# A change to a kernel

A Trainium2 kernel in raw Bass. Each change is traced through the code before it is run; then its result is given, and at the end why.

## The inputs

From the reference program:

~~~python
kernel_name = 'mk_sandwich_d1_jaxref_r8_1482c4'
_drawn_inputs = setup_inputs
def setup_inputs(seed: int=0):
    np.random.seed(seed)
    _w = jnp.asarray
    def _L0_attn_setup():
        import jax, jax.numpy as jnp
        import numpy as np
        B, N, E = (2, 256, 256)
        H, D = (16, 128)
        BASE = 10000.0
        def rope(t, offset=0):
            d = t.shape[-1]
            pos = jnp.arange(t.shape[1], dtype=jnp.float32) + offset
            inv = BASE ** (-jnp.arange(0, d, 2, dtype=jnp.float32) / d)
            ang = pos[:, None] * inv[None, :]
            cos = jnp.cos(ang)[None, :, None, :]
            sin = jnp.sin(ang)[None, :, None, :]
            t1, t2 = (t[..., :d // 2], t[..., d // 2:])
            return jnp.concatenate([t1 * cos - t2 * sin, t2 * cos + t1 * sin], axis=-1)
        key = jax.random.key(seed)
        ks = jax.random.split(key, 6)
        s = lambda k, shape, fan: jax.random.normal(k, shape, jnp.float32) / np.sqrt(fan)
        return {'x': jax.random.normal(ks[0], (B, N, E), jnp.float32), 'Wq': s(ks[1], (H * D, E), E), 'Wkv': s(ks[2], (2 * D, E), E), 'Wkvh': s(ks[3], (2 * H, E), E), 'Wg': s(ks[4], (2 * H, E), E), 'Wout': s(ks[5], (E, H * D), H * D)}
    _L0_attn_in = _L0_attn_setup()
    def _L0_ffn_setup():
        import jax, jax.numpy as jnp
        import numpy as np
        GROUP_SIZE = 64
        def ternary_quant(w_fp32, g=GROUP_SIZE):
            w = w_fp32.astype(jnp.bfloat16)
            w_g = w.reshape(-1, g)
            scale = jnp.clip(jnp.mean(jnp.abs(w_g), axis=-1, keepdims=True), 1e-08, None)
            q = jnp.clip(jnp.round(w_g / scale), -1, 1)
            w_hat = (q * scale).reshape(w.shape)
            return w + jax.lax.stop_gradient(w_hat - w)
        def rms_norm(x):
            eps = jnp.finfo(x.dtype).eps.astype(jnp.float32)
            xf = x.astype(jnp.float32)
            inv = jax.lax.rsqrt(jnp.mean(xf * xf, axis=-1, keepdims=True) + eps)
            return (xf * inv).astype(x.dtype)
        key = jax.random.key(seed)
        k1, k2, k3 = jax.random.split(key, 3)
        B, S, D = (2, 256, 256)
        H = 4 * D
        x = jax.random.normal(k1, (B, S, D), dtype=jnp.float32).astype(jnp.bfloat16)
        w_gate_up = jax.random.normal(k2, (2 * H, D), dtype=jnp.float32) * 0.02
        w_proj = jax.random.normal(k3, (D, H), dtype=jnp.float32) * 0.02
        return {'x': x, 'w_gate_up': w_gate_up, 'w_proj': w_proj}
    _L0_ffn_in = _L0_ffn_setup()
    _d = {'L0_attn_x': _L0_attn_in['x'], 'L0_attn_Wq': _L0_attn_in['Wq'], 'L0_attn_Wkv': _L0_attn_in['Wkv'], 'L0_attn_Wkvh': _L0_attn_in['Wkvh'], 'L0_attn_Wg': _L0_attn_in['Wg'], 'L0_attn_Wout': _L0_attn_in['Wout'], 'L0_ffn_w_gate_up': _L0_ffn_in['w_gate_up'], 'L0_ffn_w_proj': _L0_ffn_in['w_proj']}
    _x0 = _d['L0_attn_x']
    _d['L0_attn_x'] = jax.random.normal(jax.random.fold_in(jax.random.key(seed), 1), (16, 256, 256), dtype=_x0.dtype)
    del _x0
    return _d
def setup_inputs(seed=0):
    import zlib
    import numpy as np
    out = dict(_drawn_inputs(seed))
    spreads = {}
    factors = {}
    for name, (base, spread) in spreads.items():
        noise = np.random.default_rng([zlib.crc32(name.encode()), seed]).standard_normal(out[name].shape)
        drawn = base * np.exp(spread * noise) if base else spread * noise
        out[name] = jnp.asarray(drawn.astype(out[name].dtype))
    for name, factor in factors.items():
        out[name] = (out[name] * factor).astype(out[name].dtype)
    return out
~~~

## The kernel

This version passes the check below. Parts that the changes do not touch are left out, as marked.

~~~python
from contextlib import ExitStack
import numpy as np
import concourse.bass as bass
from concourse import mybir
F32 = mybir.dt.float32
F32R = mybir.dt.float32r
BF16 = mybir.dt.bfloat16
ACT = mybir.ActivationFunctionType
ALU = mybir.AluOpType
AX = mybir.AxisListType
P = 128
BATCH, N, E = 16, 256, 256
H, D = 16, 128
FF = 4 * E
GROUP = 64
LN_EPS = 1e-5
RMS_EPS = float(np.finfo(np.float32).eps)
ROPE_BASE = 10000.0
NT = N // P
ET = E // P
TILES = BATCH * NT
HP = 2
PAIRS = H // HP
STEPS = BATCH * PAIRS
FT = FF // P
MASKED = -1e30
ARENA = 15360
LAG = dict(project=0, cos=0, swap=0, key=0, rope=1, score=1, softmax=2, turn=3, value=4, out=5)
# ... lines 29 to 35 stand in the diff
             store=6, values=6, values_hi=7, values_lo=7, vh_late=7)
TAIL = dict(copy=5, stats=7, invert=9, norm_a=11, norm_b=12, add=14)
TAIL_LAST = dict(copy=5, stats=6, invert=6, norm_a=7, norm_b=7, add=7)
FLAG = dict(stats=0, norm=1, turn=1, up=2, sum=3, down=3, z=3, out=4)
FDRAIN = FLAG["out"]
FLEAD = 8
UNIT0 = dict(stats=-4, invert=-3, norm_a=-2, norm_b=-1, turn=0, split=0, split_lo=1, up=PAIRS + 1, multiply=PAIRS + 2)
FSTART = PAIRS + 1
FC = 2
WSTEP = dict(cast=5, sum=6, scale=7, above=9, below=10, decide=14, sign=16, change=17, finish=18, turn=23, copy=23,
             store_chunk=23, next_load=13)
CHUNKS = 6
ROUND = 2 * PAIRS
ROWS_STEP = 1
KH_LEAD = 2
PLACE_DVE = {PAIRS - 6: 0, PAIRS - 4: 1, PAIRS - 2: 2, PAIRS: 3}
PLACE_POOL = {PAIRS: 4, PAIRS + 1: 5}
def sandwich_kernel(nc, x, wq, wkv, wkvh, wg, wout, wgu, wproj, rope, out):
    ctx = ExitStack()
    with ctx:
        def sb(name, shape, dt=F32):
            return ctx.enter_context(nc.sbuf_tensor(name, shape, dt))
        def sem(name):
            return ctx.enter_context(nc.semaphore(name))
        X = sb("X", [P, TILES, E])
        wq_hi = sb("wq_hi", [P, ET, H, D], F32R)
        wq_lo = sb("wq_lo", [P, ET, H, D], F32R)
        wkv_hi = sb("wkv_hi", [P, ET, 2 * D], F32R)
        wkv_lo = sb("wkv_lo", [P, ET, 2 * D], F32R)
# ... lines 65 to 69 left out
        ident = sb("ident", [P, P])
# ... lines 71 to 75 left out
        moved = sb("moved", [P, NT * E])
# ... lines 77 to 79 left out
        vals_hi = [sb(f"vals_hi{i}", [P, NT, D], F32R) for i in range(2)]
        vals_lo = [sb(f"vals_lo{i}", [P, NT, D], F32R) for i in range(2)]
# ... lines 82 to 114 left out
        v_flat = carve(N)
        coef = carve(N)
# ... lines 117 to 179 left out
        x2_minus, x2_bias = small3[:, 40:42], small3[:, 42:44]
        z_minus, z_bias = small3[:, 44:46], small3[:, 46:48]
        minus_one = small3[:, 48:50]
        rows_dram = nc.dram_tensor("w_rows", [CHUNKS + 1, P, FF], F32, kind="Internal").ap()
        tern_dram = nc.dram_tensor("w_tern_t", [CHUNKS, P, FF // 2], F32, kind="Internal").ap()
        kh_dram = nc.dram_tensor("kh_rows", [BATCH, H, N], F32, kind="Internal").ap()
        psum = ctx.enter_context(nc.psum_tensor("psum", [P, 8, 512], F32))
        bank = [psum[:, i, :] for i in range(8)]
        Q_BANK, O_BANK, Y_BANK, F_BANK = bank[0], bank[5], bank[6], bank[7]
        S_BANK, PT_BANK = bank[1:3], bank[3:5]
        Z_BANK = [bank[4], bank[6]]
        heads = lambda ap, n: ap.rearrange("p (h n) -> p h n", n=n)
        by_rows = lambda rows, t: rows.rearrange("p t e -> p (t e)").rearrange("p (b k t c) -> p t k b c", b=4, k=ET, t=NT)[:, t]
        by_blocks = lambda x_tile: x_tile.rearrange("p (k b c) -> p k b c", k=ET, b=4)
        moved_in = moved[:, :].rearrange("p (a g c) -> p g a c", a=4, c=P // 4)
        turned_out = F_BANK.rearrange("p (g q a) -> p g a q", a=4, q=P // 4)
        consts = sem("consts")
        zeroed = sem("zeroed")
        tables_in = sem("tables_in")
        x_first, x_second, x_half, x_rest = (sem(f"x_{k}") for k in ("first", "second", "half", "rest"))
        w_in = {k: sem(f"w_in_{k}") for k in ("q0", "q1", "kv", "hg", "o")}
        w_turned, w_hi_done, w_lo_done = sem("w_turned"), sem("w_hi_done"), sem("w_lo_done")
        ln1_stats, ln1_aggr, ln1_eps, ln1_inv, ln1_biased, ln1_done = (
            sem(f"ln1_{k}") for k in ("stats", "aggr", "eps", "inv", "biased", "done"))
        xt_turned, xt_hi_done, xt_lo_done = sem("xt_turned"), sem("xt_hi_done"), sem("xt_lo_done")
        x_moved = sem("x_moved")
        kg_ready, k_swapped, k_cos_done, k_sin_done, k_ready = (
            sem(k) for k in ("kg_ready", "k_swapped", "k_cos_done", "k_sin_done", "k_ready"))
        gate_exp, gate_one, decay_done, coef_done, kvw_done, cum_done = (
# ... lines 209 to 215 stand in the diff
        ln2_done, x1_done = sem("ln2_done"), sem("x1_done")
        ln1_neg, ln2_neg = sem("ln1_neg"), sem("ln2_neg")
        last_lo_done = sem("last_lo_done")
        q_ready, q_swapped, q_cosined, q_sined, q_roped = (
            sem(k) for k in ("q_ready", "q_swapped", "q_cosined", "q_sined", "q_roped"))
        kh_in = [sem(f"kh_in{i}") for i in range(4)]
        k_scaled = sem("k_scaled")
        s_ready, s_max, p_exp, p_inv, p_ready = (
            sem(k) for k in ("s_ready", "s_max", "p_exp", "p_inv", "p_ready"))
        pt_ready, pt_hi_done, pt_lo_done, o_ready, o_hi_done, o_lo_done, y_added = (
            sem(k) for k in ("pt_ready", "pt_hi_done", "pt_lo_done", "o_ready", "o_hi_done", "o_lo_done", "y_added"))
        wt_rows, wt_in, wt_stored, wt_back = (sem(f"wt_{k}") for k in ("rows", "in", "stored", "back"))
        wt_cast, wt_summed, wt_scaled, wt_above, wt_compared, wt_decided, wt_signed, wt_changed, wt_done, wt_turned, wt_copied = (
            sem(f"wt_{k}") for k in ("cast", "summed", "scaled", "above", "compared", "decided", "signed", "changed", "done",
                                     "turned", "copied"))
        wgu_placed, wpr_placed = sem("wgu_placed"), sem("wpr_placed")
        x2_moved = sem("x2_moved")
        x2_stats, x2_aggr, x2_eps, x2_neg, x2_inv, x2_biased, x2_norm, x2_turned, x2_hi_done, x2_lo_done = (
            sem(f"x2_{k}") for k in ("stats", "aggr", "eps", "neg", "inv", "biased", "norm", "turned", "hi_done",
                                     "lo_done"))
        gate_ready, up_ready, gate_silu, h_ready, h_squared, ht_hi_done, ht_lo_done = (
            sem(k) for k in ("gate_ready", "up_ready", "gate_silu", "h_ready", "h_squared", "ht_hi_done", "ht_lo_done"))
        h_added, h_summed, sum_ready, z_floored, z_ready = (
            sem(k) for k in ("h_added", "h_summed", "sum_ready", "z_floored", "z_ready"))
        z_stats, z_aggr, z_eps, z_neg, z_inv, z_biased, z_norm, res_done = (
            sem(k) for k in ("z_stats", "z_aggr", "z_eps", "z_neg", "z_inv", "z_biased", "z_norm", "res_done"))
        tile_done = sem("tile_done")
        stored = [sem(f"stored{i}") for i in range(2)]
        block = ctx.enter_context(nc.Block())
        def at_least(eng, s, value):
            if not (isinstance(value, int) and value <= 0):
                eng.wait_ge(s, value)
# ... lines 248 to 252 left out
        def front_at(g0, s, stage):
            if g0 == 0 and FIRST.get(stage) == s:
                return PAIRS
            if g0 + 2 * PAIRS < STEPS and AHEAD.get(stage) == s:
                return g0 + 2 * PAIRS
            if 0 < g0 and g0 + PAIRS < STEPS and FRONT.get(stage) == s:
                return g0 + PAIRS
# ... lines 260 to 273 left out
        def chunks_done(c0, of=1):
# ... lines 275 to 311 left out
        FIRST_BANK = S_BANK[1]
# ... lines 313 to 334 left out
        def _(sp):
# ... lines 336 to 358 left out
                g = g0 + p
                if isinstance(g, int) and not g < STEPS:
                    return
                row = kh_flat[bass.ds(address(g * (H * N // PAIRS)), HP * N)]
                at_least(sp, k_scaled, g - 3)
                if p % PAIRS == 0:
                    sp.wait_ge(kh_stored, g * (16 // PAIRS) + 16)
                elif is_first(g, -1):
                    sp.wait_ge(kh_stored, 16)
                sp.dma_start(kh_all[p % 4], row.rearrange("(h n) -> h n", n=N).partition_broadcast(P))\
                  .then_inc(kh_in[p % 4], 16)
            def spread_blocks(rows, landed):
                flat = rows.rearrange("p t e -> p (t e)")
                for b in range(4):
                    sp.dma_start(moved[b * 32:(b + 1) * 32, :].rearrange("q (a g) -> q a g", a=4),
                                 flat[:, b * P:(b + 1) * P]).then_inc(landed, 16)
            def batch(g0, par, steps):
                for s in range(steps):
                    if isinstance(g0, int) and g0 == STEPS - PAIRS and s == 0:
                        sp.wait_ge(wt_in, 16 + 16 * CHUNKS)
                        sp.wait_ge(wt_stored, 16 + 16 * CHUNKS)
                        for c in range(CHUNKS):
                            sp.dma_start(w_final[c], tern_dram[c]).then_inc(wt_back, 16)
                    c0 = front_at(g0, s, "store")
                    if c0 is not None:
                        store_kh(c0, 1 - par)
                    if not is_first(g0, s) and not is_first(g0, s - 1):
                        spread_kh(g0, s + KH_LEAD)
                    c0 = front_at(g0, s, "move")
# ... lines 388 to 394 stand in the diff
                        if c < CHUNKS - ET:
                            o = o.rearrange("p (t e) -> p t e", e=E)
                        sp.dma_start(o, i_).then_inc(wt_rows, 16)
                    if isinstance(g0, int) and g0 == 0 and s == PAIRS - 1:
                        sp.wait_ge(w_turned, len(turns))
                        sp.dma_start(w_stage.rearrange("p (t e) -> p t e", e=E), gu_rows[0]).then_inc(wt_in, 16)
                        sp.dma_start(X[:, half:TILES, :], tile_rows[:, half:TILES, :]).then_inc(x_rest, 16)
                    c0 = chunk_at(g0, s, "next_load")
                    if c0 is not None:
                        rows = rows_flat[bass.ds(address(c0 * (P * FF // ROUND) + P * FF // 2), P * FF)]
                        sp.wait_ge(wt_rows, 16 * CHUNKS)
                        sp.dma_start(w_stage, rows.rearrange("(p f) -> p f", f=FF)).then_inc(wt_in, 16)
                    c0 = chunk_at(g0, s, "store_chunk")
                    if c0 is not None:
                        rows = tern_flat[bass.ds(address(c0 * (P * FF // 2 // ROUND) - P * FF // 4), P * FF // 2)]
                        sp.wait_ge(wt_copied, chunks_done(c0) + ROUND)
                        sp.dma_start(rows.rearrange("(p f) -> p f", f=FF // 2), w_turned_bf).then_inc(wt_stored, 16)
            store_kh(0, 0)
            for p in range(1, KH_LEAD + 2):
                spread_kh(0, p)
            sp.dma_start(X[:, 2 * NT:half, :], tile_rows[:, 2 * NT:half, :]).then_inc(x_half, 16)
            over_batches(sp, batch)
            out_rows = out.rearrange("b (t p) e -> p (b t) e", p=P)
            def move_x2(u):
                sp.wait_ge(x2_norm, u * NT + NT)
                sp.wait_ge(x2_turned, u)
                spread_blocks(x2_rows(u, u % 2), x2_moved)
            for u in range(1, 4):
                move_x2(u)
# ... lines 424 to 436 left out
        def _(pool):
            nc.gpsimd.memset(minus_half[:, :], -0.5).then_inc(zeroed, 1)
            nc.gpsimd.memset(ident[:, :], 0.0).then_inc(zeroed, 1)
# ... lines 440 to 444 left out
            for m in (ident, ident_bf):
# ... lines 446 to 593 left out
            def batch(g0, par, steps):
                for s in range(steps):
# ... lines 596 to 607 left out
                    c0 = front_at(g0, s, "invert")
# ... lines 609 to 613 left out
                    c0 = front_at(g0, s, "key_sin")
                    if c0 is not None:
                        key_sin(c0)
                    c0 = front_at(g0, s, "key_rope")
# ... lines 618 to 636 left out
        def _(pe):
            def three_passes(o, pairs_hi_lo, start=True, stop=True, skip=False):
                passes = [ab for ah, al, bh, bl in pairs_hi_lo for ab in ((ah, bh), (ah, bl), (al, bh))]
                for i, (a, b) in enumerate(passes):
                    last = nc.tensor.matmul(o, a, b, start=start and i == 0, stop=stop and i == len(passes) - 1,
                                            skip_group_check=skip)
                return last
            def keep_busy(b, count):
                for _ in range(count):
                    nc.tensor.transpose(b[:, 0:P], ident[:, :], ident[:, :])
            def turn_weight(i):
# ... lines 648 to 662 left out
                else:
                    blocks = [(b[:, (j * ET + t) * P:(j * ET + t + 1) * P],
                               stage_o[:, t, (what[1] + j) * D:(what[1] + j + 1) * D])
                              for j in range(2) for t in range(ET)]
                for o, i_ in blocks:
                    n = i_.shape[0]
                    last = nc.tensor.transpose(o, i_, ident[0:n, 0:n])
                last.then_inc(w_turned, 1)
            def turn_x(c0, par):
                at_least(pe, vh_copied, c0)
                if c0 == 0:
                    for t in range(NT):
                        pe.wait_ge(ln1_done, (t + 1) * (PAIRS // NT))
                        for k in range(ET):
                            last = nc.tensor.transpose(FIRST_BANK[:, k * N + t * P:k * N + (t + 1) * P],
                                                       xn[:, t, k * P:(k + 1) * P], ident[:, :])
                    last.then_inc(xt_turned, PAIRS)
                    return
                pe.wait_ge(ln1_done, c0 + PAIRS)
                for k in range(ET):
                    for t in range(NT):
                        last = nc.tensor.transpose(F_BANK[:, k * N + t * P:k * N + (t + 1) * P],
                                                   xn[:, t, k * P:(k + 1) * P], ident[:, :])
                last.then_inc(xt_turned, PAIRS)
            def project_keys(c0, par):
                pe.wait_ge(xt_lo_done, c0 + PAIRS)
                xs = [(xt_hi[par][:, k, :], xt_lo[par][:, k, :]) for k in range(ET)]
                three_passes(F_BANK[:, 0:N], [(wkv_hi[:, k, 0:D], wkv_lo[:, k, 0:D], *xs[k]) for k in range(ET)])
                three_passes(F_BANK[:, N:2 * N], [(whg_hi[:, k, :], whg_lo[:, k, :], *xs[k]) for k in range(ET)])\
                    .then_inc(kg_ready, PAIRS)
            def first_keys():
                halves = ((F_BANK[:, 0:N], wkv_hi, wkv_lo, slice(0, D)), (F_BANK[:, N:2 * N], whg_hi, whg_lo, slice(0, P)))
                pe.wait_ge(w_lo_done, 2)
                pe.wait_ge(xt_hi_done, PAIRS)
                for i, (o, hi, lo, c) in enumerate(halves):
                    for k in range(ET):
                        nc.tensor.matmul(o, hi[:, k, c], xt_hi[0][:, k, :], start=i == 0 and k == 0, stop=False,
                                         skip_group_check=True)
                        nc.tensor.matmul(o, lo[:, k, c], xt_hi[0][:, k, :], start=False, stop=False, skip_group_check=True)
                pe.wait_ge(xt_lo_done, PAIRS)
                for o, hi, _, c in halves:
                    for k in range(ET):
                        last = nc.tensor.matmul(o, hi[:, k, c], xt_lo[0][:, k, :], start=False, stop=k == ET - 1,
                                                skip_group_check=True)
                last.then_inc(kg_ready, PAIRS)
            def project_values(c0, par):
                if c0 > 0:
                    pe.wait_ge(cum_done, c0 + PAIRS)
                b = F_BANK if c0 else FIRST_BANK
                for t in range(NT):
                    last = three_passes(b[:, t * D:(t + 1) * D], [
                        (xt_hi[par][:, k, t * P:(t + 1) * P], xt_lo[par][:, k, t * P:(t + 1) * P],
                         wkv_hi[:, k, D:2 * D], wkv_lo[:, k, D:2 * D]) for k in range(ET)])
                last.then_inc(v_ready, PAIRS)
            def make_values(c0, par):
                pe.wait_ge(cum_done, c0 + PAIRS)
                three_passes(F_BANK[:, 0:N], [(wkv_hi[:, k, D:2 * D], wkv_lo[:, k, D:2 * D], xt_hi[par][:, k, :],
                                               xt_lo[par][:, k, :]) for k in range(ET)]).then_inc(v_made, PAIRS)
            def turn_values(c0, par):
                pe.wait_ge(v_taken, c0 - PAIRS)
                for t in range(NT):
# ... lines 724 to 732 stand in the diff
                for t in range(NT):
                    last = nc.tensor.transpose(F_BANK[:, t * 2 * H:(t + 1) * 2 * H], kv_cum[par][0:2 * H, t * P:(t + 1) * P],
                                               ident[0:2 * H, 0:2 * H])
                last.then_inc(vh_turned, PAIRS)
            def spread_first():
                pe.wait_ge(cum_done, PAIRS)
                for j in range(HP):
                    last = nc.tensor.matmul(S_BANK[0][:, j * N:(j + 1) * N], ident[0:2 * H, j:j + 1].to_broadcast([2 * H, P]),
                                            kv_cum[0][0:2 * H, :], start=True, stop=True, skip_group_check=True)
                last.then_inc(kh_spread, 1)
            def project(g0, par, s):
                at = pair_at(g0, s, LAG["project"])
                if at:
                    g, p, _ = at
                    if p == 0:
                        pe.wait_ge(xt_lo_done, g0 + PAIRS)
                    if g0 == 0:
                        pe.wait_ge(w_lo_done, 3 + p)
                    at_least(pe, q_swapped, g)
                    for j in range(HP):
                        h = p * HP + j
                        last = three_passes(Q_BANK[:, j * N:(j + 1) * N],
                                            [(wq_hi[:, k, h, :], wq_lo[:, k, h, :], xt_hi[par][:, k, :],
                                              xt_lo[par][:, k, :]) for k in range(ET)])
                    last.then_inc(q_ready, 1)
            def score(g0, par, s):
                at = pair_at(g0, s, LAG["score"])
                if at:
                    g, p, _ = at
# ... lines 762 to 773 left out
            def turn(g0, par, s):
                at = pair_at(g0, s, LAG["turn"])
                if at:
# ... lines 777 to 781 left out
                    for j in range(HP):
                        b = PT_BANK[j]
                        at_least(pe, pt_lo_done, head_count(g - 1, j))
                        nc.tensor.transpose(b[:, 0:P], tb[:, j, 2 * P:3 * P], ident[:, :])
                        nc.tensor.transpose(b[:, P:2 * P], tb[:, j, 0:P], ident[:, :])
                        nc.tensor.transpose(b[:, 2 * P:3 * P], tb[:, j, P:2 * P], ident[:, :]).then_inc(pt_ready, 1)
            def value(g0, par, s):
                at = pair_at(g0, s, LAG["value"])
                if at:
                    g, p, back = at
                    vh, vl, ph, pl = vals_hi[par ^ back], vals_lo[par ^ back], pt_hi[p % 2], pt_lo[p % 2]
# ... lines 793 to 799 left out
                    three_passes(O_BANK, [(vh[:, 0, :], vl[:, 0, :], ph[:, first], pl[:, first])], stop=False, skip=True)
                    three_passes(heads(O_BANK, N)[:, :, P:N], [(vh[:, 1, :], vl[:, 1, :], ph[:, second], pl[:, second])],
                                 start=False, skip=True).then_inc(o_ready, 1)
            def project_out(g0, par, s):
                at = pair_at(g0, s, LAG["out"])
                if at:
# ... lines 806 to 811 left out
                    for j in range(HP):
                        h = p * HP + j
                        for t in range(NT):
                            ts = slice(t * P, (t + 1) * P)
                            last = three_passes(Y_BANK[:, t * E:(t + 1) * E],
# ... lines 817 to 819 left out
                    last.then_inc(y_added, 1)
            def weights_turn(g0, s):
                c0 = chunk_at(g0, s, "turn")
                if c0 is not None:
                    b = F_BANK.bitcast(BF16)
                    pe.wait_ge(wt_done, chunks_done(c0))
                    pe.wait_ge(vh_copied, g0 + ROUND)
                    for a in range(FF // P):
                        last = nc.tensor.transpose(b[:, a * P:(a + 1) * P], w_tern[:, a * P:(a + 1) * P], ident_bf[:, :])
                    last.then_inc(wt_turned, ROUND)
            def up(u, i, c):
# ... lines 831 to 840 left out
                for half, gone in enumerate((gate_silu, h_ready)):
                    at_least(pe, gone, u * (FT // FC) + (c - 1))
                    for j in range(FC):
                        col = half * FF + (c * FC + j) * P
                        parts = [(k, part[i]) for k in range(ET) for part in (x2_hi, x2_lo)]
                        for n, (k, part) in enumerate(parts):
                            last = nc.tensor.matmul(bank[c % 2 * 2 + half][:, j * N:(j + 1) * N], wgu_t[:, k, col:col + P],
                                                    part[:, k, :], start=n == 0 and j == 0, stop=n == len(parts) - 1,
                                                    skip_group_check=True)
                    last.then_inc((gate_ready, up_ready)[half], 1)
            def turn_x2(u, i):
# ... lines 852 to 855 left out
                for k in range(ET):
                    for t in range(NT):
                        last = nc.tensor.transpose(F_BANK[:, k * N + t * P:k * N + (t + 1) * P],
                                                   x2_rows(u, i)[:, t, k * P:(k + 1) * P], ident[:, :])
                last.then_inc(x2_turned, 1)
            def sum_tiles(u, i):
                pe.wait_ge(h_summed, u + 1)
                at_least(pe, z_floored, u)
                for t in range(NT):
                    last = nc.tensor.matmul(O_BANK[:, t:t + 1], squares[i][:, 0, t * P:(t + 1) * P], ones[:, :],
                                            start=t == 0, stop=True, skip_group_check=True)
                last.then_inc(sum_ready, 1)
            def down(u, i):
                for c in range(FT // FC):
# ... lines 870 to 877 left out
                    for t in range(NT):
                        parts = [(f, part[i]) for f in range(c * FC, (c + 1) * FC) for part in (ht_hi, ht_lo)]
                        for n, (f, part) in enumerate(parts):
                            last = nc.tensor.matmul(Z_BANK[i][:, t * E:(t + 1) * E], part[:, f, t * P:(t + 1) * P],
                                                    wpr_t[:, f, :], start=c == 0 and t == 0 and n == 0, stop=f == FT - 1,
                                                    skip_group_check=True)
                last.then_inc(z_ready, 1)
            def step(u0, s):
# ... lines 886 to 898 left out
                at = unit_at(u0, s, FLAG["sum"])
# ... lines 900 to 904 left out
            def batch(g0, par, steps):
                for s in range(steps):
# ... lines 907 to 918 left out
                    c0 = front_at(g0, s, "vh_late")
                    if c0 is not None:
                        turn_vh(c0, 1 - par)
                    c0 = front_at(g0, s, "keys")
# ... lines 923 to 935 left out
                    c0 = front_at(g0, s, "turn")
                    if c0 == PAIRS:
                        turn_x(c0, 1 - par)
                    c0 = front_at(g0, s, "values")
                    if c0 is not None:
                        project_values(c0, 1 - par)
                    c0 = front_at(g0, s, "made")
                    if c0 is not None:
                        make_values(c0, 1 - par)
                    c0 = front_at(g0, s, "turned")
# ... lines 946 to 954 left out
            keep_busy(F_BANK, 9)
            turn_weight(0)
            keep_busy(F_BANK, 2)
            turn_weight(1)
            keep_busy(F_BANK, 3)
# ... lines 960 to 965 left out
        def _(act):
            def weight_hi(i):
# ... lines 968 to 970 left out
                nc.scalar.activation(o, view(bank[b]), ACT.Copy).then_inc(w_hi_done, 1)
# ... lines 972 to 977 left out
                    nc.scalar.activation(o, i_, ACT.Identity, bias=ln1_bias[:, t:t + 1],
                                         scale=ln1_rstd[:, t:t + 1]).then_inc(ln1_done, PAIRS // NT)
            def norm_y(c0, tiles):
                act.wait_ge(ln2_biased, c0 + PAIRS)
                act.wait_ge(x1_done, c0 + PAIRS)
                for t in tiles:
                    nc.scalar.activation(y_norm[:, t, :], y_sb[:, t, :], ACT.Identity, bias=ln2_bias[:, t:t + 1],
                                         scale=ln2_rstd[:, t:t + 1]).then_inc(ln2_done, PAIRS // NT)
            def split_x(c0, par):
                act.wait_ge(xt_turned, c0 + PAIRS)
                at_least(act, q_ready, c0 - PAIRS)
                nc.scalar.activation(xt_hi[par][:, :, :].rearrange("p k n -> p (k n)"), F_BANK if c0 else FIRST_BANK, ACT.Copy)\
                    .then_inc(xt_hi_done, PAIRS)
            def swap_keys(c0):
                act.wait_ge(gate_one, c0 + PAIRS)
                at_least(act, k_ready, c0)
                nc.scalar.activation(k_swap[0:D // 2, :], F_BANK[D // 2:D, 0:N], ACT.Copy).then_inc(k_swapped, PAIRS // 2)
                nc.scalar.activation(k_swap[D // 2:D, :], F_BANK[0:D // 2, 0:N], ACT.Copy).then_inc(k_swapped, PAIRS // 2)
            def gates(c0):
                act.wait_ge(kg_ready, c0 + PAIRS)
                nc.scalar.activation(F_BANK[2 * H:4 * H, N:2 * N], F_BANK[2 * H:4 * H, N:2 * N], ACT.Exp, scale=-1.0)\
                    .then_inc(gate_exp, PAIRS)
            def values_hi(c0, par):
                act.wait_ge(v_ready, c0 + PAIRS)
                at_least(act, o_ready, c0 - PAIRS)
                nc.scalar.activation(vals_hi[par][:, :, :].rearrange("p t d -> p (t d)"),
                                     (F_BANK if c0 else FIRST_BANK)[:, 0:N], ACT.Copy)\
                    .then_inc(v_hi_done, PAIRS)
# ... lines 1006 to 1012 stand in the diff
                nc.scalar.activation(y_sb.rearrange("p t e -> p (t e)"), Y_BANK, ACT.Copy).then_inc(y_copied, PAIRS)
            def swap(g0, s):
                at = pair_at(g0, s, LAG["swap"])
                if at:
                    g, p, _ = at
                    half = D // 2
                    act.wait_ge(q_cosined, g + 1)
                    at_least(act, q_roped, g - 1)
                    flat = q_swap[p % 2].rearrange("p h n -> p (h n)")
                    nc.scalar.activation(flat[0:half, :], Q_BANK[half:D, :], ACT.Copy)
                    nc.scalar.activation(flat[half:D, :], Q_BANK[0:half, :], ACT.Copy).then_inc(q_swapped, 1)
            def exponent(g0, s):
                at = pair_at(g0, s, LAG["softmax"])
                if at:
                    g, p, _ = at
                    tb = T[p % 2]
                    at_least(act, p_inv, g - 3)
                    for j in range(HP):
                        act.wait_ge(s_max, head_count(g, j))
                        nc.scalar.activation(tb[:, j, 0:2 * P], tb[:, j, 0:2 * P], ACT.Exp, scale=-1.0,
                                             bias=nmax[p % 4][:, 2 * j:2 * j + 1], accum_out=rsum[p % 4][:, 2 * j:2 * j + 1])
                        nc.scalar.activation(tb[:, j, 2 * P:3 * P], tb[:, j, 2 * P:3 * P], ACT.Exp, scale=-1.0,
                                             bias=nmax[p % 4][:, 2 * j + 1:2 * j + 2],
                                             accum_out=rsum[p % 4][:, 2 * j + 1:2 * j + 2]).then_inc(p_exp, 1)
            def split_pt(g0, par, s):
                at = pair_at(g0, s, LAG["turn"])
                if at:
                    g, p, back = at
                    vh = vh_col[par ^ back]
# ... lines 1042 to 1044 left out
                    for j in range(HP):
                        h, b = H + p * HP + j, PT_BANK[j]
                        act.wait_ge(pt_ready, head_count(g, j))
                        nc.scalar.activation(pt_hi[p % 2][:, j * N:(j + 1) * N], b[:, 0:N], ACT.Copy, scale=vh[:, 0, h:h + 1])
                        nc.scalar.activation(pt_hi[p % 2][:, HP * N + j * P:HP * N + (j + 1) * P], b[:, N:N + P], ACT.Copy,
                                             scale=vh[:, 1, h:h + 1]).then_inc(pt_hi_done, 1)
            def split_o(g0, s):
                at = pair_at(g0, s, LAG["value"])
                if at:
# ... lines 1054 to 1056 left out
                    nc.scalar.activation(o_hi[p % 2].rearrange("p h n -> p (h n)"), O_BANK, ACT.Copy).then_inc(o_hi_done, 1)
            def weights_cast(g0, s):
                c0 = chunk_at(g0, s, "cast")
                if c0 is not None:
                    act.wait_ge(wt_in, chunks_done(c0))
                    at_least(act, wt_done, chunks_done(c0) - ROUND)
                    nc.scalar.activation(w_bf, w_stage, ACT.Copy).then_inc(wt_cast, ROUND)
            def weights_copy(g0, s):
                c0 = chunk_at(g0, s, "copy")
                if c0 is not None:
                    act.wait_ge(wt_turned, chunks_done(c0))
                    nc.scalar.activation(w_turned_bf.bitcast(BF16), F_BANK.bitcast(BF16), ACT.Copy).then_inc(wt_copied, ROUND)
# ... lines 1069 to 1075 left out
            def high_hidden(u, i, c):
# ... lines 1077 to 1079 left out
                nc.scalar.activation(ht_hi[i][:, tiles, :], hid[i][:, tiles, :], ACT.Copy).then_inc(ht_hi_done, 1)
# ... lines 1081 to 1102 left out
            def split_x2(u, i):
# ... lines 1104 to 1107 left out
                nc.scalar.activation(x2_hi[i][:, :, :].rearrange("p k n -> p (k n)"), F_BANK, ACT.Copy)\
# ... lines 1109 to 1139 left out
            def batch(g0, par, steps):
                for s in range(steps):
                    exponent(g0, s)
                    first_silu(g0, s)
                    c0 = front_at(g0, s, "gates")
# ... lines 1145 to 1149 left out
                    c0 = front_at(g0, s, "values_hi")
                    if c0 is not None:
                        values_hi(c0, 1 - par)
# ... lines 1153 to 1161 left out
                    c0 = front_at(g0, s, "split")
                    if c0 is not None:
                        split_x(c0, 1 - par)
                    c0 = front_at(g0, s, "key_swap")
                    if c0 is not None:
                        swap_keys(c0)
                    for t, stage in enumerate(("norm_a", "norm_b")):
# ... lines 1169 to 1171 left out
                        c0 = front_at(g0, s, stage)
                        if c0 is not None:
                            norm_x(c0, (t,))
                    c0 = front_at(g0, s, "taken")
# ... lines 1176 to 1186 left out
                    if is_first(g0, s):
                        weight_hi(3)
                        values_hi(0, 0)
# ... lines 1190 to 1203 left out
        def _(dve):
# ... lines 1205 to 1234 left out
            def split_x(c0, par):
                dve.wait_ge(xt_hi_done, c0 + PAIRS)
                nc.vector.tensor_tensor(xt_lo[par][:, :, :].rearrange("p k n -> p (k n)"), F_BANK if c0 else FIRST_BANK,
# ... lines 1238 to 1240 left out
            def keys_cos(c0):
# ... lines 1242 to 1244 left out
                nc.vector.tensor_tensor(k_cos, F_BANK[:, 0:N], cosk, ALU.mult).then_inc(k_cos_done, PAIRS)
            def gates_one(c0):
                dve.wait_ge(gate_exp, c0 + PAIRS)
                at_least(dve, decay_done, c0)
                nc.vector.tensor_scalar(gate_e[rows, :], F_BANK[2 * H:4 * H, N:2 * N], 1.0, None, ALU.add)\
                    .then_inc(gate_one, PAIRS)
            def decay_rows(c0):
                return F_BANK[2 * H:4 * H, N:2 * N] if c0 else S_BANK[0][2 * H:4 * H, 0:N]
            def decays(c0, half):
                tokens = slice(half * P, (half + 1) * P)
                dve.wait_ge(gate_one, c0 + PAIRS)
                if half == 0:
                    if c0 == 0:
                        dve.wait_ge(w_lo_done, 2)
                    else:
                        dve.wait_ge(k_swapped, c0 + PAIRS)
                nc.vector.reciprocal(decay_rows(c0)[:, tokens], gate_e[rows, tokens]).then_inc(decay_done, PAIRS // 2)
            def coefs(c0):
                dve.wait_ge(decay_done, c0 + PAIRS)
                nc.vector.tensor_tensor_scan(coef[rows, :], ones[2 * H:4 * H, :].to_broadcast([2 * H, N]),
                                             decay_rows(c0), 1.0, ALU.mult, ALU.mult).then_inc(coef_done, PAIRS)
            def weigh_kv(c0):
                dve.wait_ge(coef_done, c0 + PAIRS)
                dve.wait_ge(k_swapped, c0 + PAIRS)
                nc.vector.tensor_tensor(F_BANK[rows, N + 1:2 * N], F_BANK[rows, N + 1:2 * N], coef[rows, 0:N - 1], ALU.mult)\
                    .then_inc(kvw_done, PAIRS)
            def sum_kv(c0, par):
                dve.wait_ge(kvw_done, c0 + PAIRS)
                at_least(dve, kh_stored, c0 * (16 // PAIRS) - 16)
# ... lines 1274 to 1279 stand in the diff
                                        vals_hi[par][:, :, :].rearrange("p t d -> p (t d)").bitcast(F32), ALU.subtract)\
                    .then_inc(v_lo_done, PAIRS)
            def copy_vh(c0, par):
                dve.wait_ge(vh_turned, c0 + PAIRS)
                dve.wait_ge(v_hi_done, c0 + PAIRS)
                at_least(dve, pt_hi_done, (c0 - PAIRS) * HP)
                first = N if c0 > PAIRS else 0
                nc.vector.tensor_copy(vh_col[par][:, :, :].rearrange("p t h -> p (t h)"), F_BANK[:, first:first + NT * 2 * H])\
                    .then_inc(vh_copied, PAIRS)
            def stats_y(c0):
                dve.wait_ge(y_copied, c0 + PAIRS)
                for t in range(NT):
                    nc.vector.bn_stats(ln2_stat[:, t, :], y_sb[:, t, :]).then_inc(ln2_stats, PAIRS // NT)
            def gather_y(c0):
                dve.wait_ge(ln2_stats, c0 + PAIRS)
                for t in range(NT):
                    nc.vector.bn_aggr(ln2_agg[:, t, :], ln2_stat[:, t, :]).then_inc(ln2_aggr, PAIRS // NT)
            def scale_first():
                dve.wait_ge(kh_spread, 1)
                dve.wait_ge(k_ready, PAIRS)
                nc.vector.tensor_tensor(k_head[0], keys[0].unsqueeze(1).to_broadcast([P, HP, N]), heads(S_BANK[0], N), ALU.mult)\
                    .then_inc(k_scaled, 1)
            def queries_cos(g0, s):
                at = pair_at(g0, s, LAG["cos"])
                if at:
                    g, p, _ = at
                    dve.wait_ge(q_ready, g + 1)
                    at_least(dve, q_roped, g - 1)
# ... lines 1308 to 1330 left out
            def split_pt(g0, par, s, j):
                at = pair_at(g0, s, LAG["turn"])
                if at:
                    g, p, back = at
                    vh, h, b = vh_col[par ^ back], H + p * HP + j, PT_BANK[j]
                    dve.wait_ge(pt_hi_done, head_count(g, j))
                    at_least(dve, o_ready, g - 1)
                    for t, (o, i) in enumerate(((slice(j * N, (j + 1) * N), slice(0, N)),
                                                (slice(HP * N + j * P, HP * N + (j + 1) * P), slice(N, N + P)))):
                        last = nc.vector.scalar_tensor_tensor(pt_lo[p % 2][:, o], b[:, i], vh[:, t, h:h + 1],
                                                              pt_hi[p % 2][:, o].bitcast(F32), ALU.mult, ALU.subtract)
                    last.then_inc(pt_lo_done, 1)
# ... lines 1343 to 1350 left out
            def weights_sum(g0, s):
                c0 = chunk_at(g0, s, "sum")
# ... lines 1353 to 1453 left out
            def split_x2(u, i):
                dve.wait_ge(x2_hi_done, u + 1)
                nc.vector.tensor_tensor(x2_lo[i][:, :, :].rearrange("p k n -> p (k n)"), F_BANK,
                                        x2_hi[i][:, :, :].rearrange("p k n -> p (k n)").bitcast(F32), ALU.subtract)\
                    .then_inc(x2_lo_done, 1)
            def step(u0, s):
# ... lines 1460 to 1466 left out
                at = unit_at(u0, s, FLAG["sum"])
# ... lines 1468 to 1478 left out
                        fold_squares(*at)
                at = unit_at(u0, s, FLAG["stats"])
                if at and at[0] > 0:
                    stats_x2(at[0])
                at = unit_at(u0, s, FLAG["turn"])
                if at and at[0] > 0:
                    turn_x2(at[0])
                at = unit_at(u0, s, FLAG["up"])
                if at:
                    multiply(*at, 2)
                at = unit_at(u0, s, FLAG["turn"])
                if at and at[0] > 0:
                    split_x2(*at)
                at = unit_at(u0, s, FLAG["z"])
                if at:
                    sum_floor(*at)
                at = unit_at(u0, s, FLAG["up"])
                if at:
                    add_squares(*at, 1)
                    multiply(*at, 3)
                    if last_unit(at[0]):
                        split_last(*at, 3)
                    add_squares(*at, 2)
            def batch(g0, par, steps):
                if isinstance(g0, int) and g0 == 0:
                    dve.wait_ge(x_second, 16)
                for s in range(steps):
                    weights_sum(g0, s)
                    weights_below(g0, s)
# ... lines 1508 to 1513 stand in the diff
                    c0 = front_at(g0, s, "split_lo")
                    if c0 is not None:
                        split_x(c0, 1 - par)
                    if first_unit_at(g0, s, "split_lo"):
                        split_x2(0, 0)
                    c0 = front_at(g0, s, "key_cos")
                    if c0 is not None:
                        keys_cos(c0)
                    for half, stage in enumerate(("decay_a", "decay_b")):
                        c0 = front_at(g0, s, stage)
                        if c0 is not None:
                            decays(c0, half)
                    c0 = front_at(g0, s, "coef")
                    if c0 is not None:
                        coefs(c0)
                    c0 = tail_at(g0, s, "stats")
                    if c0 is not None:
                        stats_y(c0)
                        gather_y(c0)
                    if is_first(g0, s - 2) or is_first(g0, s - 3):
                        queries_cos(g0, s)
                    invert_sums(g0, s)
                    c0 = front_at(g0, s, "gates_one")
                    if c0 is not None:
                        gates_one(c0)
                    for t, stage in enumerate(("stats_a", "stats_b")):
                        c0 = front_at(g0, s, stage)
                        if c0 is not None:
                            stats_x(c0, (t,))
                            if t == NT - 1:
                                gather_x(c0)
                    c0 = front_at(g0, s, "weigh")
                    if c0 is not None:
                        weigh_kv(c0)
                    c0 = front_at(g0, s, "sum")
                    if c0 is not None:
                        sum_kv(c0, 1 - par)
                    c0 = front_at(g0, s, "values_lo")
                    if c0 is not None:
                        values_lo(c0, 1 - par)
                    c0 = front_at(g0, s, "vh")
# ... lines 1555 to 1572 left out
                    c0 = front_at(g0, s, "vh_late")
                    if c0 is not None:
                        copy_vh(c0, 1 - par)
                    if is_first(g0, s):
                        values_lo(0, 0)
# ... lines 1578 to 1608 left out
def rope_tables():
    d = np.arange(0, D, 2, dtype=np.float32)
    inv = (ROPE_BASE ** (-d.astype(np.float64) / D)).astype(np.float32)
# ... lines 1612 to 1614 left out
    return np.stack([c, s, c / np.sqrt(D), s / np.sqrt(D)], axis=1).astype(np.float32)
# ... lines 1616 to 1627 left out
~~~

## The check

Each version is built for the chip and then run in the instruction-level simulator with its race detector on. The run must end, and the outputs must be finite and agree with the reference within bounds. A version can fail by a data race, a semaphore race, a deadlock, NaN or inf, wrong values, a read of memory that it has not written, or a refusal by the build. The simulator fills memory that was never written with NaN and refuses most reads of bytes that still belong to an earlier tile.

## Change 1, to the kernel above

~~~diff
--- before.py
+++ after.py
@@ -29,7 +29,7 @@
 DRAIN = LAG["out"] + 3
 VH_STEP = 1
 FRONT = dict(move=-1, turn=0, split=0, split_lo=1, keys=1, gates=2, gates_one=2, key_swap=2, key_cos=3, key_sin=3, key_rope=4,
-             decay_a=3, decay_b=4, coef=5, weigh=5, sum=5, store=6, made=5, taken=5, turned=6, values_hi=7, values_lo=7, vh=7)
+             decay_a=3, decay_b=4, coef=5, weigh=5, sum=5, store=6, made=5, taken=5, move_values=6, turned=6, fill_values=7, values_hi=7, values_lo=7, vh=7)
 AHEAD = dict(stats_a=3, stats_b=4, invert=5, norm_a=6, norm_b=6, move=7)
 FIRST = dict(stats_a=0, stats_b=0, invert=0, norm_a=1, norm_b=1, turn=2, split=2, split_lo=3, keys=3, gates=4,
              gates_one=4, key_swap=4, key_cos=5, key_sin=6, key_rope=6, decay_a=5, decay_b=6, coef=6, weigh=6, sum=6,
@@ -209,7 +209,7 @@
             sem(k) for k in ("gate_exp", "gate_one", "decay_done", "coef_done", "kvw_done", "cum_done"))
         v_ready, v_hi_done, v_lo_done, vh_turned, vh_copied = (
             sem(k) for k in ("v_ready", "v_hi_done", "v_lo_done", "vh_turned", "vh_copied"))
-        v_made, v_taken = sem("v_made"), sem("v_taken")
+        v_made, v_taken, v_moved = sem("v_made"), sem("v_taken"), sem("v_moved")
         kh_stored, kh_spread = sem("kh_stored"), sem("kh_spread")
         y_copied, ln2_stats, ln2_aggr, ln2_eps, ln2_inv, ln2_biased = (
             sem(k) for k in ("y_copied", "ln2_stats", "ln2_aggr", "ln2_eps", "ln2_inv", "ln2_biased"))
@@ -388,7 +388,15 @@
                     if c0 is not None:
                         sp.wait_ge(ln1_done, c0 + PAIRS)
                         at_least(sp, xt_turned, c0)
+                        at_least(sp, v_ready, c0)
                         spread_blocks(xn, x_moved)
+                    c0 = front_at(g0, s, "move_values")
+                    if c0 is not None:
+                        sp.wait_ge(v_taken, c0 - PAIRS)
+                        at_least(sp, v_ready, c0)
+                        for b in range(4):
+                            sp.dma_start(moved[b * 32:(b + 1) * 32, 0:N].rearrange("q (a g) -> q a g", a=4),
+                                         v_flat[:, b * NT * 32:(b + 1) * NT * 32]).then_inc(v_moved, 16)
                     if isinstance(g0, int) and g0 == 0 and s >= ROWS_STEP and s < ROWS_STEP + CHUNKS:
                         c = min(1 + s - ROWS_STEP, CHUNKS - 1)
                         o, i_ = rows_dram[1 + s - ROWS_STEP], pr_rows[c - (CHUNKS - ET)] if c >= CHUNKS - ET else gu_rows[c]
@@ -724,9 +732,6 @@
                     last = nc.tensor.transpose(F_BANK[:, N + t * 2 * H:N + (t + 1) * 2 * H],
                                                kv_cum[par][0:2 * H, t * P:(t + 1) * P], ident[0:2 * H, 0:2 * H])
                 last.then_inc(vh_turned, PAIRS)
-                for t in range(NT):
-                    last = nc.tensor.transpose(F_BANK[:, t * D:(t + 1) * D], v_flat[:, t * P:(t + 1) * P], ident[:, :])
-                last.then_inc(v_ready, PAIRS)
             def turn_vh(c0, par):
                 pe.wait_ge(cum_done, c0 + PAIRS)
                 pe.wait_ge(v_lo_done, c0 + PAIRS)
@@ -1006,7 +1011,9 @@
             def take_values(c0):
                 act.wait_ge(v_made, c0 - PAIRS)
                 at_least(act, v_ready, c0)
-                nc.scalar.activation(v_flat, F_BANK[:, 0:N], ACT.Copy).then_inc(v_taken, PAIRS)
+                nc.scalar.activation(v_flat.rearrange("p (b t c) -> p t b c", b=4, t=NT),
+                                     F_BANK[:, 0:N].rearrange("p (t b c) -> p t b c", t=NT, b=4), ACT.Copy)\
+                    .then_inc(v_taken, PAIRS)
             def copy_y(c0):
                 act.wait_ge(y_added, c0 + PAIRS)
                 act.wait_ge(ln2_done, c0 + PAIRS)
@@ -1274,6 +1281,11 @@
                 nc.vector.tensor_tensor_scan(kv_cum[par][rows, :], ones[rows, :].to_broadcast([2 * H, N]), F_BANK[rows, N:2 * N],
                                              0.0, ALU.mult, ALU.add)\
                     .then_inc(cum_done, PAIRS)
+            def fill_values(c0):
+                dve.wait_ge(v_moved, (c0 // PAIRS - 1) * 64)
+                dve.wait_ge(vh_turned, c0 + PAIRS)
+                nc.vector.transpose(F_BANK[:, 0:N].rearrange("p (t q a) -> p t a q", t=NT, a=4),
+                                    moved[:, 0:N].rearrange("p (a t c) -> p t a c", a=4, t=NT)).then_inc(v_ready, PAIRS)
             def values_lo(c0, par):
                 dve.wait_ge(v_hi_done, c0 + PAIRS)
                 nc.vector.tensor_tensor(vals_lo[par][:, :, :].rearrange("p t d -> p (t d)"), (F_BANK if c0 else FIRST_BANK)[:, 0:N],
@@ -1508,6 +1520,9 @@
                     weights_decide(g0, s)
                     weights_sign(g0, s)
                     weights_finish(g0, s)
+                    c0 = front_at(g0, s, "fill_values")
+                    if c0 is not None and c0 > PAIRS:
+                        fill_values(c0)
                     c0 = front_at(g0, s, "turn")
                     if c0 is not None and c0 > PAIRS:
                         turn_x(c0)
~~~

### Trace

1. The diff, hunk by hunk.
 - FRONT gains `move_values=6` and `fill_values=7`.
 - A semaphore `v_moved` is added.
 - SP: `move` also waits on `v_ready`. New `move_values` issues four DMAs from `v_flat` into `moved[:, 0:N]`, adding 16 each to `v_moved`.
 - PE: `turn_values` loses the two `v_flat` transposes into `F_BANK[:, 0:N]` and the `v_ready` increment.
 - ACT: `take_values` writes `v_flat` in (b t c) order.
 - DVE: new `fill_values` does a 32x32 block transpose of `moved[:, 0:N]` into `F_BANK[:, 0:N]` and adds PAIRS to `v_ready`. It is called at stage 7 for c0 > PAIRS.

2. Stage counts. PAIRS = 8, so FRONT stages run for g0 = 8, 16, ..., 112 with c0 = g0+8 = 16 ... 120. `project_values` serves c0 = 0 and 8 and leaves v_ready = 16. `make_values(16)` leaves v_made = 8 = c0 - 8. `take_values(16)` waits for v_made 8 and v_ready 16, then v_taken = 8. `move_values` waits `sp.wait_ge(v_taken, c0 - PAIRS)` = 8. The four DMAs bring v_moved to 64, and `fill_values` waits (16//8 - 1)*64 = 64. Middle trip c0 = 64: v_taken 56, v_moved 7*64 = 448, seven trips made. Last, c0 = 120: 14*64 = 896, fourteen trips made. The full increment of every DMA is demanded, and all four feed one total with none of the next trip in flight, because the next `take_values` waits on `v_ready`. The counts agree.

3. Can `moved` be overwritten under a reader? `move_values(c0)` follows DVE `turn_x(c0)`, which reads `moved`. v_taken comes after v_made, cum_done, the key projection's `xt_lo_done` wait, `xt_hi_done`, and `act.wait_ge(xt_turned, c0 + PAIRS)`, so the x read is complete. In the other direction, `move` at s=7 of g0 has c0 = g0+16 and waits `at_least(sp, v_ready, c0)`. `fill_values(g0+8)` leaves v_ready = g0+16, exactly that value. On the first trip g0=0, v_ready 16 comes from PE's two projections. The two uses alternate safely.

4. Is `v_flat` safe? ACT rewrites it only after `at_least(act, v_ready, c0)`. That implies the former fill, hence v_moved, hence landed DMAs. This closes by the fill's own wait. The arena lines that place other buffers over `v_flat` are mostly left out. The last v_moved increment lies before the last v_ready, so any guard built on the old v_ready still covers the new reader.

5. F_BANK collisions. The Trainium skill's PSUM page says two engines in one bank and quadrant at once raise an error, so `fill_values` must be apart from PE and ACT.
 - PE's kv_cum transposes precede `dve.wait_ge(vh_turned, c0 + PAIRS)`.
 - ACT's read in `take_values` precedes v_taken, hence v_moved.
 - ACT's `values_hi` waits v_ready c0+8, now given by the fill.
 - PE's `weights_turn` waits `vh_copied` g0+ROUND, after `copy_vh`, which itself waits `v_hi_done`.
 - `values_lo` on DVE reads what the fill wrote only after `v_hi_done`, a semaphore chain through ACT.

 The bank has one user at a time here.

6. Can the queues lock up? SP at s=6 issues the kh row for two steps ahead before waiting for v_taken, which ACT gives from its stage 5. ACT needs PE's stage 5, which needs DVE's stage 5. DVE at s=7 then waits for SP's s=6 DMAs, and SP's s=7 `move` waits for DVE's s=7 fill, which does not depend on later SP work. No cycle appears in the printed lines.

7. Expression `c0 // PAIRS`: loop values may be runtime expressions, and the definition of the loop variable is left out. The pages do not say whether `//` works on it; nothing is rested on this.

8. Operand legality of the fill. One input in SBUF, output fp32 in PSUM: 4-byte writes by VectorE are allowed. Partition starts are 0. Each DMA destination keeps its partitions in dim 0 (32 of them), with a and g inside the row.

9. Data layout up to `moved`. After `make_values`, F_BANK[d, n] is V transposed, with n = t*128 + b*32 + c. `take_values` gives v_flat[d, b*64 + t*32 + c]. The DMA for b has source [128, 64] and destination [32, 4, 64], walked q, a, g. So moved[b*32+q, a*64 + t*32 + c] = V[token t*128+b*32+c, d = 4q+a]. Along a row of `moved` the blocks of 32 stand in the order (a, t).

10. The transpose itself. Wanted: F_BANK[b*32+c, t*128 + 4q + a] = V[t*128+b*32+c, 4q+a]. The output view is `"p (t q a) -> p t a q"`, shape [128, 2, 4, 32], so its blocks are walked t outer, a inner, and q runs at step 4. The input view is `"p (a t c) -> p a t c"`, shape [128, 4, 2, 32], so its blocks are walked a outer, t inner. Do the k-th blocks correspond?
 - k=0: input (a0, t0), output (t0, a0). Right.
 - k=1: input (a0, t1), output (t0, a1). Token half 1, feature 4q lands at token half 0, feature 4q+1. Wrong.
 - k=2: input (a1, t0), output (t0, a2). Wrong.
 - k=3: input (a1, t1), output (t0, a3). Wrong.
 - k=4: input (a2, t0), output (t1, a0). Wrong.
 - k=7: input (a3, t1), output (t1, a3). Right.

 Six of eight blocks are misplaced. The x version shows the contrast: `moved_in` is `"p (a g c) -> p g a c"` and `turned_out` is `"p (g q a) -> p g a q"`, both g outer and a inner. Here the input view was not permuted the same way.

11. Does anything undo it? `values_hi` copies F_BANK[:, 0:N] straight to `vals_hi[par]` as (t d), `values_lo` takes the remainder from the same bytes, and `value` multiplies vh[:, 0, :] with the first token half. The permutation is consistent between hi and lo, so the sum is a finite but scrambled V. It mixes tokens of both halves, breaking causality as well as the match with `Wout` columns. Batches 2 to 15 are all affected.

12. Weighing. Synchronisation, counts and bank use hold in every place that the printed lines allow to be traced. The certain fault is the block order of the transpose, present on every schedule. The two views also differ in shape, [128,4,2,32] against [128,2,4,32], with equal element counts. A shape check in the builder could stop it earlier, but no page states one. All values moved are written and finite, so the forecast is a completed run whose outputs for most batches differ strongly from the reference.

Verdict before the run: it gives wrong values (chance of passing: 3 in 100).

### Result

The version passed the check.

## Why change 1 passed

A near version failed with a data race:

~~~text
RaceCondition: Single-core race (core 0)
WRITE(moved) without proper synchronization with prior op READ(moved) which is DVE instruction #298, but this WRITE is only synchronized with DVE instructions through #283. The current op is SDMA packets on HWDGE queue of SP (qSPDynamicHW) engines 0,1,2,3,4,5,6,7,8,9,10,11,12,13,14,15 (#46 on engine 0).
Prior Instruction I-16461 : DVE StreamTranspose out=[dt.float32@psum_set+3584:[[4096, 128], [128, 2], [1, 4], [4, 32]]] in=[dt.float32@moved_set:[[512, 128], [32, 2], [64, 4], [1, 32]]]  update:S[v_ready]+=8
[cut]
~~~

From that version to this one:

~~~diff
--- before.py
+++ after.py
@@ -389,5 +389,5 @@
                         sp.wait_ge(ln1_done, c0 + PAIRS)
                         at_least(sp, xt_turned, c0)
-                        at_least(sp, v_ready, c0 - PAIRS)
+                        at_least(sp, v_ready, c0)
                         spread_blocks(xn, x_moved)
                     c0 = front_at(g0, s, "move_values")
~~~

The easiest break is reuse of `moved`. `fill_values` reads `moved[:, 0:N]` at stage 7, and SP's `move` refills `moved` at step 7 of the same batch through `spread_blocks(xn, x_moved)`. With g0 = 8, the fill for c0 = 16 raises `v_ready` from 16 to 24, and `move` has c0 = 24. `at_least(sp, v_ready, c0)` therefore waits for exactly that fill.

The near version waited for c0 - PAIRS = 16, already reached, so the next x tile could land during the read. The message names the pair: a WRITE to `moved` by SP's queue against DVE #298, the transpose that updates `v_ready` by 8, while the write is ordered only through DVE #283. `ln1_done` and `xt_turned` did not cover that later reader.

The layout also holds. The message prints the input as `[32, 2], [64, 4], [1, 32]` and the output as `[128, 2], [1, 4], [4, 32]`: both walk t outer and a inner. Block (t, a) takes V[t*128+b*32+c, 4q+a] to row b*32+c, column t*128+4q+a, as the values need. The rule that decides the pair is the message's: a write must be ordered after the prior read. The code's counts supply that order.

On a chip. No chip run of this version is shown, and a pass in the simulator leaves that open.

The trace in hindsight. Step 10 went wrong. It gave the input view as `"p (a t c) -> p a t c"` with shape [128, 4, 2, 32]. The instruction in the message has t at step 32 with count 2 outside a at step 64 with count 4, which is `p t a c`. The near version differs only in the SP wait, so this version has the same operand. The trace did not copy that operand exactly before numbering blocks; rereading it, and matching the t and a order of both views, would have shown all eight blocks in place.

Step 11's scrambled V and step 12's unequal shapes fall with it, so the fault named does not exist. Step 3 was right: it found that `move` at c0 = g0+16 needs exactly the `v_ready` left by the fill, the real risk. Step 7's doubt over `c0 // PAIRS` did not stop the build.

To carry over. When a second reader is given a shared staging buffer, check that the next writer waits for the count left by that reader's current trip, not the previous one. When a block transpose goes through two rearranged views, copy both exactly and compare the order of their block axes before following any block.
